# A change to a kernel

A Trainium2 kernel in raw Bass. Each change is traced through the code before it is run; then its result is given, and at the end why.

## The inputs

From the reference program:

~~~python
kernel_name = 'mk_adaln_d1_jaxref_r4_0a29e5'
_drawn_inputs = setup_inputs
def setup_inputs(seed: int=0):
    np.random.seed(seed)
    _w = jnp.asarray
    def _L0_attn_setup():
        import jax, jax.numpy as jnp
        import numpy as np
        B, C, L = (64, 128, 1024)
        key = jax.random.key(seed)
        x = jax.random.normal(key, (B, C, L), dtype=jnp.float32)
        return {'x': x}
    _L0_attn_in = _L0_attn_setup()
    def _L0_ffn_setup():
        import jax, jax.numpy as jnp
        import numpy as np
        D_MODEL = 1024
        D_FF = 2752
        key = jax.random.key(seed)
        k1, k2, k3, k4 = jax.random.split(key, 4)
        x = jax.random.normal(k1, (2, 512, D_MODEL), dtype=jnp.float32)
        W_gate = jax.random.normal(k2, (D_FF, D_MODEL), dtype=jnp.float32) * D_MODEL ** (-0.5)
        W_up = jax.random.normal(k3, (D_FF, D_MODEL), dtype=jnp.float32) * D_MODEL ** (-0.5)
        W_down = jax.random.normal(k4, (D_MODEL, D_FF), dtype=jnp.float32) * D_FF ** (-0.5)
        return {'x': x, 'W_gate': W_gate, 'W_up': W_up, 'W_down': W_down}
    _L0_ffn_in = _L0_ffn_setup()
    _L0_c = _w((lambda *s: np.random.randn(*s).astype(np.float32) * 0.05)(2, 1024))
    _L0_wmod = _w((lambda *s: np.random.randn(*s).astype(np.float32) * 0.05)(1024, 6 * 1024) * 1024 ** (-0.5))
    _d = {'L0_attn_x': _L0_attn_in['x'], 'L0_ffn_W_gate': _L0_ffn_in['W_gate'], 'L0_ffn_W_up': _L0_ffn_in['W_up'], 'L0_ffn_W_down': _L0_ffn_in['W_down'], 'L0_c': _L0_c, 'L0_wmod': _L0_wmod}
    _x0 = _d['L0_attn_x']
    _d['L0_attn_x'] = jax.random.normal(jax.random.fold_in(jax.random.key(seed), 1), (2, 2048, 1024), dtype=_x0.dtype)
    del _x0
    return _d
def setup_inputs(seed=0):
    import zlib
    import numpy as np
    out = dict(_drawn_inputs(seed))
    spreads = {}
    factors = {}
    for name, (base, spread) in spreads.items():
        noise = np.random.default_rng([zlib.crc32(name.encode()), seed]).standard_normal(out[name].shape)
        drawn = base * np.exp(spread * noise) if base else spread * noise
        out[name] = jnp.asarray(drawn.astype(out[name].dtype))
    for name, factor in factors.items():
        out[name] = (out[name] * factor).astype(out[name].dtype)
    return out
~~~

## The kernel

This version passes the check below. Parts that the changes do not touch are left out, as marked.

~~~python
import numpy as np
import concourse.bass as bass
from concourse import mybir
from concourse.alu_op_type import AluOpType as ALU
F32 = mybir.dt.float32
F32R = mybir.dt.float32r
ACT = mybir.ActivationFunctionType
P = 128
NB = 2
D = 1024
C = 2048
F = 2752
KD = D // P
CC = 256
T = NB * CC
NCH = C // CC
NPAIR = NCH // 2
NMOD = 6
FT = F // P
TAIL = F - FT * P
# ... lines 21 to 25 left out
GU = 2 * KD * P
GUT = KD * P
DN = HT * P
NGU = FT + 1
NDN = 2 * KD
NSLOT = NGU + NDN
P_DN0 = HALF0
P_GU1 = P_DN0 + KD
P_TAIL = P_GU1 + HALF1
P_DN1 = P_TAIL + 1
# ... lines 36 to 49 stand in the diff
def build(nc, x, wgu, wgut, wdn, cT, eye, wmod, out):
    base = (nc.sbuf_base + 63) // 64 * 64
    K = 1024
    def sb(name, shape, dt, at):
        return nc.alloc_sbuf_tensor_at(name, [P] + shape, dt, offset=base + at)
    xbuf = [sb("xbuf0", [2, KD, NB, CC], F32, 32 * K), sb("xbuf1", [2, KD, NB, CC], F32, 64 * K)]
    dbuf = [sb("dbuf0", [2, KD, NB, CC], F32, 96 * K), sb("dbuf1", [2, KD, NB, CC], F32, 0)]
    x2_next = sb("x2_next", [KD, NB, CC], F32, 0)
    h_next = sb("h_next", [KD, NB, CC], F32, 16 * K)
    h_hi = sb("h_hi", [HT, T], F32R, 32 * K)
    h_lo = sb("h_lo", [HT, T], F32R, 54 * K)
# ... lines 61 to 71 stand in the diff
    at = [180 * K]
    def small(name, shape, dt=F32):
        size = int(np.prod(shape)) * 4
        t = sb(name, shape, dt, at[0])
        at[0] += (size + 31) // 32 * 32
# ... lines 77 to 93 stand in the diff
    xs = small("xs", [5, KD])
    mod = small("mod", [NMOD, NB, KD])
    ca1 = small("ca1", [NB, KD])
    cb1 = small("cb1", [NB, KD])
    gate_a = small("gate_a", [2, NB, KD])
    gate_t = small("gate_t", [2, NB, KD])
    score = small("score", [NB, NB, KD])
    prob = small("prob", [NB, NB, KD])
# ... lines 102 to 116 stand in the diff
    sem = nc.alloc_semaphore
# ... lines 118 to 129 stand in the diff
    dve_chain, pool_chain, pool_passed = sem("dve_chain"), sem("pool_chain"), sem("pool_passed")
    raw_loaded = [sem(f"raw_loaded{r}") for r in range(2)]
    hi_ready, lo_ready, slot_done = sem("hi_ready"), sem("lo_ready"), sem("slot_done")
    gu_bank_free, y_bank_free = sem("gu_bank_free"), sem("y_bank_free")
    silu_done, h_hi_done, h_ready = sem("silu_done"), sem("h_hi_done"), sem("h_ready")
    xn_hi_ready, xn_ready = sem("xn_hi_ready"), sem("xn_ready")
# ... lines 136 to 143 stand in the diff
        return ap[:, None, :].broadcast_to([P, n, T])
    def tok(ap):
        return ap.rearrange("p k b c -> p k (b c)")
    def kind_of(p):
        if p < P_DN0:
            return "gu", p, GU
        if p < P_GU1:
            return "dn", p - P_DN0, DN
        if p < P_TAIL:
            return "gu", p - KD, GU
        if p == P_TAIL:
            return "tail", FT, GUT
        return "dn", p - P_DN1 + KD, DN
    STEPS = []
    for first, end in ((0, 2), (2, P_DN0), (P_DN0, P_GU1), (P_GU1, P_TAIL), (P_TAIL, P_DN1), (P_DN1, P_DN1 + 1), (P_DN1 + 1, NSLOT)):
# ... lines 159 to 163 left out
        for first, n, per in STEPS:
# ... lines 165 to 170 left out
    block = nc.Block()
    with block as block:
        @block.sync
        def _(sp):
            def load_part(w):
                if w >= WM_RING:
                    sp.wait_ge(mod_done, w - WM_RING + 1)
                sp.dma_start(wm[w % WM_RING][:], wmod[w]).then_inc(wm_loaded[w % WM_RING], 16)
            def load_pair(a):
                if a >= 2:
                    sp.wait_ge(centred, 4 * (a - 1))
                chunk = 2 * ((a + 1) % NPAIR)
                for h in range(2):
                    sp.dma_start(tok(xbuf[a % 2][:, h]), x[chunk + h].rearrange("p (k t) -> p k t", k=KD)).then_inc(
# ... lines 185 to 191 stand in the diff
                    load_part(w)
            for w in range(WM_RING * (NPAIR - 1), NPART):
                load_part(w)
            def load_slot(p, ahead, e):
                kind, n, size = kind_of(p % NSLOT)
                r = p % 2
                if not (isinstance(e, int) and e == 0 and isinstance(ahead, int) and p < 2):
                    sp.wait_ge(lo_ready, e * NSLOT + ahead + (p - 1))
                if kind == "gu":
                    src = wgu[bass.ds(ahead + n, 1), :, :]
                elif kind == "tail":
                    src = wgut[0:1, :, :]
# ... lines 204 to 214 stand in the diff
                sp.dma_start(out[bass.ds(e, 1), :, bass.ds((ahead + m) * T, T)].rearrange("o p t -> (o p) t"),
                             acc[:, bass.ds(ahead + m, 1), :, :].rearrange("p o b c -> p (o b c)")).then_inc(out_stored, 16)
            def chunk(e, last):
                def one(p, ahead):
# ... lines 219 to 222 left out
                    if p == 1 and not last:
                        sp.wait_ge(next_free, e + 1)
                        sp.dma_start(x2_next[:].rearrange("p k b c -> p (k b c)"),
                                     x[bass.ds(e + 1, 1), :, :].rearrange("o p w -> (o p) w")).then_inc(next_x, 16)
                        sp.dma_start(stat1.rearrange("p s t -> p (s t)"),
                                     stats_dram[bass.ds(e + 1, 1), :, :].rearrange("o s t -> o (s t)").broadcast_to(
                                         [P, 2 * T])).then_inc(next_stat, 16)
# ... lines 230 to 232 left out
                chunk(e, False)
            chunk(NCH - 1, True)
            sp.wait_ge(out_stored, 16 * KD * NCH)
        @block.gpsimd
# ... lines 237 to 259 stand in the diff
                def pause(sem_, value):
                    pool.wait_ge(sem_, value)
                    pool.sem_inc(pool_passed, 1)
                def link(ins):
                    ins.then_inc(pool_chain, 1)
                    count[0] += 1
                    pause(pool_chain, e * total + (chain0 + count[0]))
# ... lines 267 to 278 left out
                hk, xk = tok(h_next), tok(x2_next)
                for k in range(KD):
                    link(g.tensor_tensor(hk[:, k, :], xk[:, k, :], stat1[:, 0, :], ALU.subtract))
                    link(g.tensor_tensor(hk[:, k, :], hk[:, k, :], stat1[:, 1, :], ALU.mult))
                    for n in range(NB):
                        cols = slice(n * CC, (n + 1) * CC)
# ... lines 285 to 300 left out
                for k in range(KD):
# ... lines 302 to 304 left out
                    else:
                        link(g.tensor_tensor(pool_sq, hk[:, k, :], hk[:, k, :], ALU.mult))
                        ins = g.tensor_tensor(pool_acc, pool_acc, pool_sq, ALU.add)
# ... lines 308 to 321 left out
            pool.wait_ge(coef_ready, 1)
# ... lines 323 to 327 left out
            pool.wait_ge(out_stored, (NCH - 1) * 16 * KD)
            for k in range(KD):
                g.tensor_copy(tok(acc)[:, k, :], tok(x2_next)[:, k, :]).then_inc(acc_ready, 1)
        @block.scalar
# ... lines 332 to 345 stand in the diff
                    act.wait_ge(mean_mm, t * 4 + (2 * u + h + 3))
                    act.wait_ge(mean_saved[u], t * 16 + 16)
                    s.mul(mean[:, u, h, :], ps_mean[h], 1.0 / D).then_inc(mean_ready, 1)
                def save(u, which, rows, ready, saved):
                    act.wait_ge(ready, t * 4 + (2 * u + 4))
                    chunk = t * 4 + 2 if u == 0 else t * -4 + 4
                    s.dma_start(stats_dram[bass.ds(chunk, 2), which, :].rearrange("(o h) t -> o h t", o=1),
                                rows[0:1, u]).then_inc(saved[u], 16)
                def square(u, h, js):
# ... lines 355 to 371 stand in the diff
                            n = 2 * u * KD + NB * k + b
                            act.wait_ge(xhat_ready, t * (4 * KD) + (n + 1))
                            act.wait_ge(sqsum_done, t * (4 * KD) + (4 * KD + n - 1))
                            s.activation(junk_a[:, b], dbuf[u][:, :, k, b, :], ACT.Square,
# ... lines 376 to 421 stand in the diff
                act.wait_ge(raw_loaded[r], e * (8 * NSLOT) + 8 * ahead + (16 * (p // 2) + 16))
# ... lines 423 to 430 stand in the diff
                    kind, n, _ = kind_of(p)
                    if kind != "dn":
                        rows = P if kind == "gu" else TAIL
                        act.wait_ge(slot_done, e * NSLOT + ahead + (p + 1))
                        act.wait_ge(gu_bank_free, e * NGU + ahead + (n + 1))
                        s.activation(sg[n % 2][0:rows, :], ps_gate[n % 2][0:rows, :], ACT.Silu).then_inc(silu_done, 1)
                    if not (last and p + 2 >= NSLOT):
                        split_hi(p + 2, ahead, e)
                    if p == P_GU1 - 1 and not last:
                        act.wait_ge(stat2_mm, e * 2 + 1)
                        s.mul(mean2, ps_mean2, 1.0 / D).then_inc(mean2_ready, 1)
# ... lines 442 to 444 left out
                    if p == P_DN1 and not last:
                        act.wait_ge(h_next_ready, e + 1)
                        for k in range(KD):
                            s.copy(xn_hi[:, k, :], tok(h_next)[:, k, :]).then_inc(xn_hi_ready, 1)
# ... lines 449 to 451 left out
            chunk(NCH - 1, True)
        @block.vector
        def _(dve):
            v = nc.vector
# ... lines 456 to 476 stand in the diff
                                               rstd[:, u, :, b * CC:(b + 1) * CC], ALU.mult, ALU.mult,
                                               accum_out=part[:, u, b, k:k + 1]).then_inc(xhat_ready, 1)
                def cross(u, k):
                    n = KD * u + k
                    dve.wait_ge(xhat_ready, t * (4 * KD) + NB * (n + 1))
                    dve.wait_ge(cross_done, t * (2 * KD) + (2 * KD + n - 1))
                    v.tensor_tensor_reduce(junk_v[:, k % 2], dbuf[u][:, :, k, 0, :], dbuf[u][:, :, k, 1, :], 1.0, 0.0, ALU.mult,
                                           ALU.add, accum_out=part[:, u, 4, k:k + 1]).then_inc(cross_done, 1)
                centre(0, 0)
# ... lines 486 to 494 stand in the diff
                for u in range(2):
                    dve.wait_ge(rstd_ready, t * 4 + (2 * u + 4))
                    for k in range(KD):
# ... lines 498 to 505 stand in the diff
                ins.then_inc(dve_chain, 1)
# ... lines 507 to 523 stand in the diff
            link(v.tensor_tensor(xs[:], sums[:, 0], sums[:, 1], ALU.add))
            sa = mod[:, 0]
            w0, w1, w2, w3, w4 = (t_[:] for t_ in tmp)
# ... lines 527 to 543 left out
            for m in range(NB):
                ins = v.tensor_tensor(score[:, :, m], score[:, :, m], w0, ALU.subtract)
# ... lines 546 to 550 left out
            for m in range(NB):
                ins = v.tensor_tensor(prob[:, :, m], prob[:, :, m], w1, ALU.mult)
            link(ins)
            ga = gate_a[:, 0]
            for n in range(NB):
                v.scalar_tensor_tensor(att[:, n, n], prob[:, n, n], 1.0, ga[:, n], ALU.add, ALU.mult)
                ins = v.tensor_tensor(att[:, n, 1 - n], prob[:, n, 1 - n], ga[:, n], ALU.mult)
            link(ins)
            for n in range(NB):
                v.tensor_tensor(coef[:, 0, n], att[:, n, n], ca1[:, n], ALU.mult)
                v.tensor_tensor(coef[:, 1, n], att[:, n, 1 - n], ca1[:, 1 - n], ALU.mult)
                v.tensor_tensor(w2[:, n], att[:, n, n], sa[:, n], ALU.mult)
                ins = v.tensor_tensor(w3[:, n], att[:, n, 1 - n], sa[:, 1 - n], ALU.mult)
# ... lines 564 to 569 stand in the diff
                    ins = v.scalar_tensor_tensor(u_0[:, k, n, :], xhat_0[:, k, 1 - n, :], coef[:, 1, n, k:k + 1],
                                                 u_0[:, k, n, :], ALU.mult, ALU.add)
                link(ins)
# ... lines 573 to 587 stand in the diff
                    cols = slice(n * CC, (n + 1) * CC)
                    ins = v.scalar_tensor_tensor(xn_lo[:, k, cols], d_0[:, k, n, :], mod[:, 3, n, k:k + 1],
                                                 xn_hi[:, k, cols].bitcast(F32), ALU.add, ALU.subtract)
                ins.then_inc(xn_ready, 1)
# ... lines 592 to 613 stand in the diff
                    kind, n, _ = kind_of(p)
                    if kind == "gu":
                        i = n if n < HALF0 else n - HALF0
                        tile = bass.ds(ahead + i, 1)
                        dve.wait_ge(silu_done, e * NGU + ahead + (n + 1))
                        dve.wait_ge(h_ready, e * NGU + ahead + (n + 1))
                        v.tensor_tensor(prod[:], ps_up[n % 2], sg[n % 2][:], ALU.mult).then_inc(gu_bank_free, 1)
                        dve.wait_ge(gu_bank_free, e * NGU + ahead + (n + 3))
                        v.tensor_scalar(h_hi[:, tile, :].rearrange("p o t -> p (o t)"), prod[:], 1.0, None,
                                        ALU.mult).then_inc(h_hi_done, 1)
                        dve.wait_ge(h_hi_done, e * NGU + ahead + (n + 1))
# ... lines 625 to 637 left out
                    else:
# ... lines 639 to 642 left out
                        for b in range(NB):
                            tile = acc[:, bass.ds(ahead + m, 1), b, :].rearrange("p o c -> p (o c)")
                            ins = v.scalar_tensor_tensor(tile, ps_y[n % 2][:, b * CC:(b + 1) * CC],
# ... lines 646 to 652 left out
                    if p == P_DN1 and not last:
                        for k in range(KD):
                            dve.wait_ge(xn_hi_ready, e * KD + (KD + k + 1))
                            v.tensor_tensor(xn_lo[:, k, :], tok(h_next)[:, k, :], xn_hi[:, k, :].bitcast(F32),
                                            ALU.subtract).then_inc(xn_ready, 1)
# ... lines 658 to 662 left out
        def _(pe):
            mm = nc.tensor.matmul
            pe.wait_ge(ones_ready, 1)
# ... lines 666 to 691 stand in the diff
                    pe.wait_ge(x_loaded[u][h], t * 16 + 16)
                    pe.wait_ge(mean_ready, t * 4 + (i + 1))
                    for k in range(PRE, KD):
                        mm(ps_mean[h], ones[:], tok(xbuf[u][:, h])[:, k, :], start=k == PRE, stop=False)
# ... lines 696 to 737 stand in the diff
                pe.wait_ge(lo_ready, e * NSLOT + ahead + (p + 1))
                pe.wait_ge(gu_bank_free, e * NGU + ahead + (n + 1))
                for j, bank in enumerate((ps_gate[n % 2], ps_up[n % 2]) if kind == "gu" else (ps_gate[n % 2],)):
# ... lines 741 to 748 left out
            def down(p, ahead, e):
                _, n, _ = kind_of(p)
                half = n // KD
                r = p % 2
                bank = ps_y[n % 2]
# ... lines 754 to 796 left out
def kernel(L0_attn_x, L0_ffn_W_gate, L0_ffn_W_up, L0_ffn_W_down, L0_c, L0_wmod):
# ... lines 798 to 805 left out
    halves = [np.stack(blocks[:HALF0]), np.stack(blocks[HALF0:])]
    dn = np.stack([h.reshape(HT, P, KD, P).transpose(2, 1, 0, 3) for h in halves])
    arrays = {
        "x": chunks_of(xin),
        "wgu": np.ascontiguousarray(gu).reshape(FT, P, GU),
# ... lines 811 to 817 stand in the diff
    args = [nc.dram_tensor(n, a.shape, mybir.dt.from_np(a.dtype), kind="ExternalInput").ap() for n, a in arrays.items()]
    out = nc.dram_tensor("out", (NCH, P, KD * T), F32, kind="ExternalOutput").ap()
    build(nc, *args, out)
# ... lines 821 to 823 left out
~~~

## The check

Each version is built for the chip and then run in the instruction-level simulator with its race detector on. The run must end, and the outputs must be finite and agree with the reference within bounds. A version can fail by a data race, a semaphore race, a deadlock, NaN or inf, wrong values, a read of memory that it has not written, or a refusal by the build. The simulator fills memory that was never written with NaN and refuses most reads of bytes that still belong to an earlier tile.

## Change 1, to the kernel above

~~~diff
--- before.py
+++ after.py
@@ -36,14 +36,17 @@
 assert NSLOT == P_DN1 + KD and NSLOT % 2 == 0 and NGU % 2 == 0
 WPART = 256
 NPART = NMOD * D // WPART
-LPP = WPART // P
 WM_RING = 3
-WM_BODY = 6
-TSL = T // P
+BLOCK = 512
+NCOL = BLOCK // P
+GROUP = [6, 6, 8, 4]
+FIRST = [sum(GROUP[:i]) for i in range(len(GROUP))]
+ROWS = [n * WPART // BLOCK * NB for n in GROUP]
 SQ_PER = 2
 NSQ = KD // SQ_PER
-PRE = KD // 2
-assert NPAIR % 2 == 0 and WM_BODY % WM_RING == 0 and WM_BODY * NPAIR // 2 * 2 == NPART and NMOD % 2 == 0
+PRE = 6
+SQ_PRE = 3
+assert NPAIR == 4 and sum(GROUP) == NPART and 2 * WPART == BLOCK and GROUP[0] == GROUP[1] == 2 * WM_RING
 EPS = 1e-5
 GATE_MIN = 0.25
 SCORE_SCALE = float(np.float32(1.0) / np.sqrt(np.float32(C)))
@@ -61,11 +64,12 @@
     xn_hi = sb("xn_hi", [KD, T], F32R, 76 * K)
     xn_lo = sb("xn_lo", [KD, T], F32R, 92 * K)
     acc = sb("acc", [KD, NB, CC], F32, 108 * K)
-    wm = [sb(f"wm{r}", [KD, WPART], F32, (128 + 8 * r) * K) for r in range(WM_RING)]
-    w_hi = [sb(f"w_hi{r}", [GU], F32R, (124 + 8 * r) * K) for r in range(2)]
-    w_lo = [sb(f"w_lo{r}", [GU], F32R, (140 + 8 * r) * K) for r in range(2)]
-    w_raw = [sb(f"w_raw{r}", [GU], F32, (156 + 8 * r) * K) for r in range(2)]
-    mean = sb("mean", [2, 2, T], F32, 164 * K)
+    w_hi = [sb(f"w_hi{r}", [GU], F32R, (124 + 24 * r) * K) for r in range(2)]
+    w_lo = [sb(f"w_lo{r}", [GU], F32R, (132 + 24 * r) * K) for r in range(2)]
+    w_raw = [sb(f"w_raw{r}", [GU], F32, (140 + 24 * r) * K) for r in range(2)]
+    mean = sb("mean", [2, 2, T], F32, 128 * K)
+    sq_pair = sb("sq_pair", [2, T], F32, 136 * K)
+    wm = [sb(f"wm{r}", [KD, WPART], F32, (148 + 8 * r) * K) for r in range(WM_RING)]
     sq = sb("sq", [2, SQ_PER, T], F32, 172 * K)
     sg = [sb(f"sg{r}", [T], F32, (172 + 2 * r) * K) for r in range(2)]
     prod = sb("prod", [T], F32, 176 * K)
@@ -77,17 +81,13 @@
         return t
     presum = small("presum", [2, T])
     rstd = small("rstd", [2, 2, T])
-    scratch = small("scratch", [2, T])
+    std = small("std", [2, T])
     junk_a = small("junk_a", [2, 2, CC])
     junk_v = small("junk_v", [2, 2, CC])
     ones = small("ones", [P])
-    ident = small("ident", [P])
-    std_col = small("std_col", [2, 2, TSL])
-    r_col = small("r_col", [2, 2, TSL])
-    std2_col = small("std2_col", [TSL])
-    r2_col = small("r2_col", [TSL])
+    eye_t = small("eye_t", [max(ROWS)])
     ct = small("ct", [KD, NB])
-    silu_c = small("silu_c", [KD, NB])
+    silu_pad = small("silu_pad", [KD, 2 * max(ROWS) - NB])
     eps_t = small("eps_t", [1])
     part = small("part", [2, 5, KD])
     sums = small("sums", [2, 5, KD])
@@ -102,15 +102,16 @@
     tmp = [small(f"tmp{i}", [NB, KD]) for i in range(5)]
     att = small("att", [NB, NB, KD])
     coef = small("coef", [3, NB, KD])
+    mod_rows = [presum[:, i, :] for i in range(2)]
     pool_u, pool_v = presum[:, 0, :], presum[:, 1, :]
-    pool_acc, pool_sq = scratch[:, 0, :], scratch[:, 1, :]
+    pool_acc, pool_sq = std[:, 0, :], std[:, 1, :]
     stat1 = junk_a[:].rearrange("p r h c -> p r (h c)")
     mean2, std2, rstd2 = rstd[:, 0, 0, :], rstd[:, 0, 1, :], rstd[:, 1, 0, :]
     x_0, xhat_0, u_0, d_0 = xbuf[1][:, 0], dbuf[1][:, 0], xbuf[0][:, 0], xbuf[0][:, 1]
     assert base + at[0] <= nc.sbuf_usable_end, (base + at[0], nc.sbuf_usable_end)
     ps = nc.alloc_psum_tensor("ps", [P, 8, T], F32)
-    ps_mean, ps_rstd = [ps[:, 0, :], ps[:, 1, :]], [ps[:, 2, :], ps[:, 3, :]]
-    ps_mod, ps_var = [ps[:, 4, :], ps[:, 5, :]], [ps[:, 6, 0:TSL], ps[:, 7, 0:TSL]]
+    ps_mean, ps_var = [ps[:, 0, :], ps[:, 1, :]], [ps[:, 6, :], ps[:, 7, :]]
+    ps_rows, ps_mod = [ps[:, 4, :], ps[:, 5, :], ps[:, 3, :], ps[:, 5, :]], [ps[:, 2, :], ps[:, 4, :], ps[:, 2, :]]
     ps_gate, ps_up, ps_y = [ps[:, 0, :], ps[:, 1, :]], [ps[:, 2, :], ps[:, 3, :]], [ps[:, 4, :], ps[:, 5, :]]
     ps_mean2, ps_var2 = ps[:, 6, :], ps[:, 7, :]
     stats_dram = nc.dram_tensor("stats", [NCH, 2, T], F32, kind="Internal").ap()
@@ -118,12 +119,14 @@
     c_loaded, eye_loaded, eps_ready, ones_ready = sem("c_loaded"), sem("eye_loaded"), sem("eps_ready"), sem("ones_ready")
     x_loaded = [[sem(f"x_loaded{u}{h}") for h in range(2)] for u in range(2)]
     presum_ready, mean_mm, mean_ready = sem("presum_ready"), sem("mean_mm"), sem("mean_ready")
-    centred, sq_ready, sq_used = sem("centred"), sem("sq_ready"), sem("sq_used")
-    std_ready, r_col_ready, rstd_mm, rstd_ready = sem("std_ready"), sem("r_col_ready"), sem("rstd_mm"), sem("rstd_ready")
+    centred, sq_ready, sq_added = sem("centred"), sem("sq_ready"), sem("sq_added")
+    sq_pair_used, sum_done = sem("sq_pair_used"), sem("sum_done")
+    std_ready, rstd_ready = sem("std_ready"), sem("rstd_ready")
     mean_saved, rstd_saved = ([sem(f"{w}_saved{u}") for u in range(2)] for w in ("mean", "rstd"))
     xhat_ready, sqsum_done, cross_done = sem("xhat_ready"), sem("sqsum_done"), sem("cross_done")
     wm_loaded = [sem(f"wm_loaded{r}") for r in range(WM_RING)]
-    silu_ready, mod_done = sem("silu_ready"), sem("mod_done")
+    silu_zeroed, silu_ready, mod_done = sem("silu_zeroed"), sem("silu_ready"), sem("mod_done")
+    rows_copied, mod_ready = sem("rows_copied"), sem("mod_ready")
     sums_ready = sem("sums_ready")
     shifted, exp_done, coef_ready = sem("shifted"), sem("exp_done"), sem("coef_ready")
     u0_ready, x20_ready, d20_ready, t20_ready = sem("u0_ready"), sem("x20_ready"), sem("d20_ready"), sem("t20_ready")
@@ -136,8 +139,7 @@
     next_free, next_x, next_stat = sem("next_free"), sem("next_x"), sem("next_stat")
     acc_ready, out_stored = sem("acc_ready"), sem("out_stored")
     sum2_ready, sq2_ready, stat2_mm = sem("sum2_ready"), sem("sq2_ready"), sem("stat2_mm")
-    mean20_mm, std20_ready, r20_ready, rstd20_mm = (
-        sem("mean20_mm"), sem("std20_ready"), sem("r20_ready"), sem("rstd20_mm"))
+    sq20_ready, sq20_used, mean20_mm, std20_ready = sem("sq20_ready"), sem("sq20_used"), sem("mean20_mm"), sem("std20_ready")
     mean2_ready, std2_ready, rstd2_ready, h_next_ready = (
         sem("mean2_ready"), sem("std2_ready"), sem("rstd2_ready"), sem("h_next_ready"))
     def bc(ap, n):
@@ -185,7 +187,7 @@
                         x_loaded[a % 2][h], 16)
             load_pair(0)
             sp.dma_start(ct[:], cT).then_inc(c_loaded, 16)
-            sp.dma_start(ident[:], eye).then_inc(eye_loaded, 16)
+            sp.dma_start(eye_t[0:max(ROWS), :], eye).then_inc(eye_loaded, 16)
             for a in range(1, NPAIR):
                 load_pair(a)
                 for w in range(WM_RING * (a - 1), WM_RING * a):
@@ -204,11 +206,12 @@
                 else:
                     src = wdn[bass.ds(ahead + n, 1), :, :]
                 sp.dma_start(w_raw[r][:, 0:size], src.rearrange("o p w -> (o p) w")).then_inc(raw_loaded[r], 16)
+            load_slot(0, 0, 0)
+            sp.wait_ge(mod_done, NPART)
+            load_slot(1, 0, 0)
             for u in range(2):
                 sp.wait_ge(mean_saved[u], 16 + 16 * (NPAIR // 2))
                 sp.wait_ge(rstd_saved[u], 16 + 16 * (NPAIR // 2))
-            load_slot(0, 0, 0)
-            load_slot(1, 0, 0)
             def store(p, ahead, e):
                 m = p - P_DN1
                 sp.wait_ge(y_bank_free, e * NDN + ahead + (2 + KD + m + 1))
@@ -237,23 +240,39 @@
         def _(pool):
             g = nc.gpsimd
             g.memset(ones[:], 1.0).then_inc(ones_ready, 1)
-            per_half = PRE - 1
+            g.memset(silu_pad[:], 0.0).then_inc(silu_zeroed, 1)
+            pool.sem_inc(sq_added, 1)
+            links_of = PRE - 2
             with pool.Fori(0, NPAIR // 2) as t:
-                for u in range(2):
-                    for h in range(2):
-                        done = t * (4 * (per_half - 1)) + (2 * u + h) * (per_half - 1)
-                        pool.wait_ge(x_loaded[u][h], t * 16 + 16)
-                        pool.wait_ge(mean_mm, t * 4 + (2 * u + h + 1))
-                        xk = tok(xbuf[u][:, h])
-                        for k in range(1, PRE):
-                            ins = g.tensor_tensor(presum[:, h, :], xk[:, 0, :] if k == 1 else presum[:, h, :], xk[:, k, :],
-                                                  ALU.add)
-                            if k < PRE - 1:
-                                ins.then_inc(pool_chain, 1)
-                                pool.wait_ge(pool_chain, done + k)
-                            else:
-                                ins.then_inc(presum_ready, 1)
-            chain0 = NPAIR * 2 * (per_half - 1)
+                def presums(u, h):
+                    i = 2 * u + h
+                    pool.wait_ge(x_loaded[u][h], t * 16 + 16)
+                    pool.wait_ge(mean_mm, t * 4 + (i + 1))
+                    xk = tok(xbuf[u][:, h])
+                    for k in range(1, PRE):
+                        ins = g.tensor_tensor(presum[:, h, :], xk[:, 0, :] if k == 1 else presum[:, h, :], xk[:, k, :], ALU.add)
+                        if k < PRE - 1:
+                            ins.then_inc(pool_chain, 1)
+                            pool.wait_ge(pool_chain, t * (4 * links_of) + (i * links_of + k))
+                        else:
+                            ins.then_inc(presum_ready, 1)
+                def add_squares(u, h):
+                    i = 2 * u + h
+                    for j in range(SQ_PRE):
+                        m = i * SQ_PRE + j
+                        pool.wait_ge(sq_ready, t * (4 * NSQ) + (i * NSQ + j + 1))
+                        pool.wait_ge(sq_pair_used, t * (4 * SQ_PRE) + (m + 1))
+                        g.tensor_tensor(sq_pair[:, m % 2, :], sq[:, j % 2, 0, :], sq[:, j % 2, 1, :], ALU.add).then_inc(
+                            sq_added, 1)
+                presums(0, 0)
+                presums(0, 1)
+                presums(1, 0)
+                add_squares(0, 0)
+                presums(1, 1)
+                add_squares(0, 1)
+                add_squares(1, 0)
+                add_squares(1, 1)
+            chain0 = NCH * links_of
             def chunk(e, first):
                 count = [0]
                 total = chunk_links
@@ -332,14 +351,14 @@
         def _(act):
             s = nc.scalar
             act.wait_ge(c_loaded, 16)
-            s.activation(silu_c[:], ct[:], ACT.Silu).then_inc(silu_ready, 1)
+            act.wait_ge(silu_zeroed, 1)
+            s.activation(silu_pad[:, :, max(ROWS) - NB:max(ROWS)], ct[:], ACT.Silu).then_inc(silu_ready, 1)
             act.wait_ge(eps_ready, 1)
             for u in range(2):
                 act.sem_inc(mean_saved[u], 16)
                 act.sem_inc(rstd_saved[u], 16)
             act.sem_inc(mean_ready, 2)
             act.sem_inc(std_ready, 2)
-            act.sem_inc(rstd_ready, 2)
             act.sem_inc(sqsum_done, 4 * KD)
             with act.Fori(0, NPAIR // 2) as t:
                 def copy_mean(u, h):
@@ -355,17 +374,17 @@
                     i = 2 * u + h
                     for j in js:
                         act.wait_ge(centred, t * 8 + (2 * i + j * 2 // NSQ + 1))
-                        act.wait_ge(sq_used, t * (4 * NSQ) + (i * NSQ + j + 1))
+                        if j == 1:
+                            act.wait_ge(sum_done, t * 4 + (i + 1))
+                        else:
+                            act.wait_ge(sq_added, t * (4 * SQ_PRE) + (i * SQ_PRE + max(0, j - 1) + 1))
                         s.activation(sq[:, j % 2], tok(dbuf[u][:, h])[:, j * SQ_PER:(j + 1) * SQ_PER, :], ACT.Square).then_inc(
                             sq_ready, 1)
                 def root(u, h):
-                    act.wait_ge(sq_used, t * (4 * NSQ) + ((2 * u + h + 1) * NSQ + 2))
-                    s.activation(std_col[:, u, h], ps_var[h], ACT.Sqrt, bias=eps_t[:, 0:1], scale=1.0 / D).then_inc(
-                        std_ready, 1)
-                def spread(u, h):
-                    act.wait_ge(rstd_mm, t * 4 + (2 * u + h + 1))
-                    act.wait_ge(rstd_saved[u], t * 16 + 16)
-                    s.copy(rstd[:, u, h, :], ps_rstd[h]).then_inc(rstd_ready, 1)
+                    i = 2 * u + h
+                    act.wait_ge(sum_done, t * 4 + (i + 2))
+                    act.wait_ge(rstd_ready, t * 4 + (i + 1))
+                    s.activation(std[:, h, :], ps_var[h], ACT.Sqrt, bias=eps_t[:, 0:1], scale=1.0 / D).then_inc(std_ready, 1)
                 def square_sums(u, ks):
                     for k in ks:
                         for b in range(NB):
@@ -376,46 +395,36 @@
                                          accum_out=part[:, u, 2 + b, k:k + 1]).then_inc(sqsum_done, 1)
                 first, second = range(NSQ // 2), range(NSQ // 2, NSQ)
                 copy_mean(0, 0)
-                for u, h in ((0, 0), (0, 1), (1, 0), (1, 1)):
-                    square(u, h, first)
-                    if h == 0:
-                        copy_mean(u, 1)
-                        save(u, 0, mean, mean_ready, mean_saved)
-                    elif u == 0:
-                        copy_mean(1, 0)
-                    else:
-                        spread(0, 0)
-                        spread(0, 1)
-                    square(u, h, second)
-                    root(u, h)
+                square(0, 0, first)
+                copy_mean(0, 1)
+                save(0, 0, mean, mean_ready, mean_saved)
+                square(0, 0, second)
+                square(0, 1, first)
+                copy_mean(1, 0)
+                root(0, 0)
+                square(0, 1, second)
+                square(1, 0, first)
+                copy_mean(1, 1)
+                save(1, 0, mean, mean_ready, mean_saved)
+                root(0, 1)
+                square(1, 0, second)
+                square(1, 1, first)
+                root(1, 0)
+                square(1, 1, second)
+                root(1, 1)
                 save(0, 1, rstd, rstd_ready, rstd_saved)
-                square_sums(0, range(KD // 2))
-                spread(1, 0)
-                spread(1, 1)
+                square_sums(0, range(KD))
                 save(1, 1, rstd, rstd_ready, rstd_saved)
-                square_sums(0, range(KD // 2, KD))
                 square_sums(1, range(KD))
+            def copy_rows(i):
+                act.wait_ge(mod_done, FIRST[i] + GROUP[i])
+                if i >= 2:
+                    act.wait_ge(mod_ready, i - 1)
+                s.copy(mod_rows[i % 2][0:ROWS[i], :], ps_rows[i][0:ROWS[i], :]).then_inc(rows_copied, 1)
+            copy_rows(0)
+            copy_rows(1)
             act.wait_ge(shifted, 1)
             s.activation(prob[:], score[:], ACT.Exp).then_inc(exp_done, 1)
-            act.wait_ge(coef_ready, 1)
-            for k in range(KD):
-                for n in range(NB):
-                    ins = s.activation(u_0[:, k, n, :], xhat_0[:, k, n, :], ACT.Identity,
-                                       bias=coef[:, 2, n, k:k + 1], scale=coef[:, 0, n, k:k + 1])
-                ins.then_inc(u0_ready, 1)
-            for j in range(NSQ):
-                n = NCH * NSQ + j
-                act.wait_ge(d20_ready, 1 + j * 2 // NSQ)
-                act.wait_ge(sq_used, n + 1)
-                s.activation(sq[:, j % 2], tok(d_0)[:, j * SQ_PER:(j + 1) * SQ_PER, :], ACT.Square).then_inc(sq_ready, 1)
-            act.wait_ge(sq_used, (NCH + 1) * NSQ + 2)
-            s.activation(std2_col[:], ps_var[1], ACT.Sqrt, bias=eps_t[:, 0:1], scale=1.0 / D).then_inc(std20_ready, 1)
-            for k in range(KD):
-                act.wait_ge(t20_ready, k + 1)
-                for n in range(NB):
-                    ins = s.activation(xn_hi[:, k, n * CC:(n + 1) * CC], d_0[:, k, n, :], ACT.Identity,
-                                       bias=mod[:, 3, n, k:k + 1])
-                ins.then_inc(xn_hi_ready, 1)
             def split_hi(p, ahead, e):
                 _, _, size = kind_of(p % NSLOT)
                 r = p % 2
@@ -423,8 +432,30 @@
                 if p >= 2:
                     act.wait_ge(slot_done, e * NSLOT + ahead + (p - 1))
                 s.copy(w_hi[r][:, 0:size], w_raw[r][:, 0:size]).then_inc(hi_ready, 1)
-            act.wait_ge(mod_done, NPART)
+            act.wait_ge(coef_ready, 1)
+            for k in range(KD):
+                for n in range(NB):
+                    ins = s.activation(u_0[:, k, n, :], xhat_0[:, k, n, :], ACT.Identity,
+                                       bias=coef[:, 2, n, k:k + 1], scale=coef[:, 0, n, k:k + 1])
+                ins.then_inc(u0_ready, 1)
+            for u in range(2):
+                act.wait_ge(mean_saved[u], 16 + 16 * (NPAIR // 2))
             split_hi(0, 0, 0)
+            copy_rows(2)
+            for j in range(NSQ):
+                act.wait_ge(d20_ready, 1 + j * 2 // NSQ)
+                if j >= 2:
+                    act.wait_ge(sq20_used, j - 1)
+                s.activation(sq[:, j % 2], tok(d_0)[:, j * SQ_PER:(j + 1) * SQ_PER, :], ACT.Square).then_inc(sq20_ready, 1)
+            act.wait_ge(sq20_used, NSQ)
+            s.activation(std2, ps_var2, ACT.Sqrt, bias=eps_t[:, 0:1], scale=1.0 / D).then_inc(std20_ready, 1)
+            for k in range(KD):
+                act.wait_ge(t20_ready, k + 1)
+                for n in range(NB):
+                    ins = s.activation(xn_hi[:, k, n * CC:(n + 1) * CC], d_0[:, k, n, :], ACT.Identity,
+                                       bias=mod[:, 3, n, k:k + 1])
+                ins.then_inc(xn_hi_ready, 1)
+            copy_rows(3)
             split_hi(1, 0, 0)
             def chunk(e, last):
                 def one(p, ahead):
@@ -456,21 +487,23 @@
             v.memset(eps_t[:], EPS).then_inc(eps_ready, 1)
             v.memset(sums[:], 0.0).then_inc(sums_ready, 1)
             v.memset(part[:], 0.0).then_inc(sums_ready, 1)
+            dve.sem_inc(rstd_ready, 2)
             dve.sem_inc(cross_done, 2 * KD)
             dve.wait_ge(sums_ready, 2)
             with dve.Fori(0, NPAIR // 2) as t:
-                def centre(u, h, halves=(0, 1)):
+                def centre(u, h):
                     i = 2 * u + h
                     dve.wait_ge(mean_ready, t * 4 + (i + 3))
                     dve.wait_ge(sqsum_done, t * (4 * KD) + 2 * KD * (u + 1))
                     dve.wait_ge(cross_done, t * (2 * KD) + KD * (u + 1))
-                    for q in halves:
+                    for q in range(2):
                         ks = slice(q * KD // 2, (q + 1) * KD // 2)
                         v.tensor_tensor(tok(dbuf[u][:, h])[:, ks], tok(xbuf[u][:, h])[:, ks], bc(mean[:, u, h, :], KD // 2),
                                         ALU.subtract).then_inc(centred, 1)
                 def invert(u, h):
                     dve.wait_ge(std_ready, t * 4 + (2 * u + h + 3))
-                    v.reciprocal(r_col[:, u, h], std_col[:, u, h]).then_inc(r_col_ready, 1)
+                    dve.wait_ge(rstd_saved[u], t * 16 + 16)
+                    v.reciprocal(rstd[:, u, h, :], std[:, h, :]).then_inc(rstd_ready, 1)
                 def normalise(u, k):
                     for b in range(NB):
                         v.scalar_tensor_tensor(dbuf[u][:, :, k, b, :], dbuf[u][:, :, k, b, :], 1.0,
@@ -486,9 +519,8 @@
                 centre(0, 1)
                 centre(1, 0)
                 invert(0, 0)
-                centre(1, 1, (0,))
+                centre(1, 1)
                 invert(0, 1)
-                centre(1, 1, (1,))
                 dve.wait_ge(sums_ready, t + 2)
                 v.tensor_tensor(sums[:], sums[:], part[:], ALU.add).then_inc(sums_ready, 1)
                 dve.wait_ge(sums_ready, t + 3)
@@ -498,8 +530,8 @@
                         normalise(u, k)
                         if k:
                             cross(u, k - 1)
-                        if u == 0 and k in (1, 2):
-                            invert(1, k - 1)
+                        if u == 0 and k in (2, 4):
+                            invert(1, (k - 2) // 2)
                     cross(u, KD - 1)
             links = [0]
             def link(ins):
@@ -507,17 +539,20 @@
                 links[0] += 1
                 dve.wait_ge(dve_chain, links[0])
             half = NMOD // 2
-            def modulation(j):
-                scale1 = (ca1, cb1)[j]
-                dve.wait_ge(mod_done, (j + 1) * NPART // 2)
-                link(v.tensor_copy(mod[:, half * j:half * (j + 1)],
-                                   ps_mod[j][:, 0:half * KD * NB].rearrange("p (i k b) -> p i b k", i=half, k=KD)))
-                v.tensor_scalar(scale1[:], mod[:, half * j + 1], 1.0, None, ALU.add)
+            def take(turned, bank, rows, first, last):
+                dve.wait_ge(mod_ready, turned)
+                columns = bank[:, 0:NCOL * rows].rearrange("p (c i b n) -> p i n b c", c=NCOL, b=D // BLOCK, n=NB)
+                for i in range(first, last):
+                    ins = v.tensor_copy(mod[:, i].rearrange("p n (b c) -> p n b c", c=NCOL), columns[:, i - first])
+                link(ins)
+            def gate(j):
                 link(v.tensor_scalar(gate_t[:, j], mod[:, half * j + 2], 0.0, 2.0, ALU.is_ge, ALU.mult))
                 link(v.tensor_scalar(gate_t[:, j], gate_t[:, j], -1.0, None, ALU.add))
                 link(v.tensor_tensor(gate_a[:, j], mod[:, half * j + 2], gate_t[:, j], ALU.mult))
                 link(v.scalar_tensor_tensor(gate_a[:, j], gate_a[:, j], GATE_MIN, gate_t[:, j], ALU.max, ALU.mult))
-            modulation(0)
+            take(2, ps_mod[0], ROWS[0] + ROWS[1], 0, half)
+            v.tensor_scalar(ca1[:], mod[:, 1], 1.0, None, ALU.add)
+            gate(0)
             dve.wait_ge(sqsum_done, (NPAIR + 2) * 2 * KD)
             dve.wait_ge(cross_done, (NPAIR + 2) * KD)
             link(v.tensor_tensor(sums[:], sums[:], part[:], ALU.add))
@@ -564,6 +599,12 @@
             link(ins)
             v.tensor_tensor(coef[:, 2], w2, w3, ALU.add).then_inc(coef_ready, 1)
             dve.wait_ge(coef_ready, 1)
+            def split_lo(p, ahead, e):
+                _, _, size = kind_of(p % NSLOT)
+                r = p % 2
+                dve.wait_ge(hi_ready, e * NSLOT + ahead + (p + 1))
+                v.tensor_tensor(w_lo[r][:, 0:size], w_raw[r][:, 0:size], w_hi[r][:, 0:size].bitcast(F32),
+                                ALU.subtract).then_inc(lo_ready, 1)
             for k in range(KD):
                 dve.wait_ge(u0_ready, k + 1)
                 for n in range(NB):
@@ -573,15 +614,18 @@
                 v.tensor_tensor(acc[:, k], u_0[:, k], x_0[:, k], ALU.add).then_inc(x20_ready, 1)
             dve.wait_ge(x20_ready, KD)
             v.nop().then_inc(next_free, 1)
-            modulation(1)
             dve.wait_ge(mean20_mm, 1)
             for q in range(2):
                 ks = slice(q * KD // 2, (q + 1) * KD // 2)
                 v.scalar_tensor_tensor(tok(d_0)[:, ks], bc(ps_mean2, KD // 2), -1.0 / D, tok(acc)[:, ks], ALU.mult,
                                        ALU.add).then_inc(d20_ready, 1)
+            take(3, ps_mod[1], ROWS[2], half, half + 2)
+            link(v.tensor_scalar(cb1[:], mod[:, half + 1], 1.0, None, ALU.add))
+            split_lo(0, 0, 0)
             dve.wait_ge(std20_ready, 1)
-            v.reciprocal(r2_col[:], std2_col[:]).then_inc(r20_ready, 1)
-            dve.wait_ge(rstd20_mm, 1)
+            for u in range(2):
+                dve.wait_ge(rstd_saved[u], 16 + 16 * (NPAIR // 2))
+            link(v.reciprocal(rstd2, std2))
             def low(k):
                 dve.wait_ge(xn_hi_ready, k + 1)
                 for n in range(NB):
@@ -592,22 +636,17 @@
             for k in range(KD):
                 for n in range(NB):
                     ins = v.scalar_tensor_tensor(d_0[:, k, n, :], d_0[:, k, n, :], cb1[:, n, k:k + 1],
-                                                 ps_rstd[0][:, n * CC:(n + 1) * CC], ALU.mult, ALU.mult)
+                                                 rstd2[:, n * CC:(n + 1) * CC], ALU.mult, ALU.mult)
                 ins.then_inc(t20_ready, 1)
                 if k:
                     low(k - 1)
             low(KD - 1)
+            take(4, ps_mod[2], ROWS[3], half + 2, 2 * half)
+            gate(1)
             dve.sem_inc(gu_bank_free, 2)
             dve.sem_inc(y_bank_free, 2)
             dve.sem_inc(h_ready, 1)
             dve.sem_inc(acc_ready, KD)
-            def split_lo(p, ahead, e):
-                _, _, size = kind_of(p % NSLOT)
-                r = p % 2
-                dve.wait_ge(hi_ready, e * NSLOT + ahead + (p + 1))
-                v.tensor_tensor(w_lo[r][:, 0:size], w_raw[r][:, 0:size], w_hi[r][:, 0:size].bitcast(F32),
-                                ALU.subtract).then_inc(lo_ready, 1)
-            split_lo(0, 0, 0)
             split_lo(1, 0, 0)
             def chunk(e, last):
                 def one(p, ahead):
@@ -666,26 +705,22 @@
             pe.wait_ge(silu_ready, 1)
             pe.wait_ge(eye_loaded, 16)
             pe.sem_inc(mean_mm, 2)
-            pe.sem_inc(sq_used, 2)
-            def modulate(r, bank, col):
-                for l in range(LPP):
-                    for k in range(KD):
-                        ins = mm(bank[:, bass.ds(col + l * NB, NB)], wm[r][:, k, l * P:(l + 1) * P], silu_c[:, k, :],
-                                 start=k == 0, stop=k == KD - 1)
+            pe.sem_inc(sq_pair_used, 2)
+            pe.sem_inc(sum_done, 1)
+            def modulate(r, bank, j, group):
+                rows, block, cols = ROWS[group], j // 2, slice(j % 2 * WPART, (j % 2 + 1) * WPART)
+                start = max(ROWS) - NB - block * NB
+                for k in range(KD):
+                    ins = mm(bank[0:rows, cols], silu_pad[:, k, start:start + rows], wm[r][:, k, :],
+                             start=j == k == 0, stop=j == GROUP[group] - 1 and k == KD - 1)
                 ins.then_inc(mod_done, 1)
-            def sum_squares(bank, t, i):
-                for j in range(NSQ):
-                    pe.wait_ge(sq_ready, t * (4 * NSQ) + (i * NSQ + j + 1))
-                    for k in range(SQ_PER):
-                        for c in range(TSL):
-                            ins = mm(bank[:, c:c + 1], sq[:, j % 2, k, c * P:(c + 1) * P], ones[:, 0:1],
-                                     start=j == k == c == 0, stop=j == NSQ - 1 and k == SQ_PER - 1 and c == TSL - 1)
-                    ins.then_inc(sq_used, 1)
-                return ins
-            def spread(bank, col):
-                for c in range(TSL):
-                    ins = mm(bank[:, c * P:(c + 1) * P], col[:, c:c + 1].broadcast_to([P, P]), ident[:], start=True, stop=True)
-                return ins
+            def turn(group, bank, rows, at):
+                pe.wait_ge(rows_copied, group + 1)
+                n = ROWS[group]
+                for c in range(NCOL):
+                    ins = mm(bank[:, c * rows + at:c * rows + at + n], mod_rows[group % 2][0:n, c * P:(c + 1) * P],
+                             eye_t[0:n, 0:n], start=True, stop=True)
+                ins.then_inc(mod_ready, 1)
             with pe.Fori(0, NPAIR // 2) as t:
                 def means(u, h):
                     i = 2 * u + h
@@ -696,42 +731,52 @@
                     pe.wait_ge(presum_ready, t * 4 + (i + 1))
                     mm(ps_mean[h], ones[:], presum[:, h, :], start=False, stop=True).then_inc(mean_mm, 1)
                 def variances(u, h):
-                    pe.wait_ge(std_ready, t * 4 + (2 * u + h + 1))
-                    sum_squares(ps_var[h], t, 2 * u + h)
-                def rows(u):
-                    for h in range(2):
-                        i = 2 * u + h
-                        pe.wait_ge(r_col_ready, t * 4 + (i + 1))
-                        pe.wait_ge(rstd_ready, t * 4 + (i + 1))
-                        spread(ps_rstd[h], r_col[:, u, h]).then_inc(rstd_mm, 1)
-                def parts(j0):
-                    for j in range(j0, j0 + WM_BODY // 3):
-                        pe.wait_ge(wm_loaded[j % WM_RING], t * (16 * (WM_BODY // WM_RING)) + (16 * (j // WM_RING) + 16))
-                        modulate(j % WM_RING, ps_mod[0], t * (WM_BODY * LPP * NB) + j * LPP * NB)
+                    i = 2 * u + h
+                    pe.wait_ge(std_ready, t * 4 + (i + 1))
+                    for j in range(SQ_PRE):
+                        m = i * SQ_PRE + j
+                        pe.wait_ge(sq_added, t * (4 * SQ_PRE) + (m + 2))
+                        mm(ps_var[h], ones[:], sq_pair[:, m % 2, :], start=j == 0, stop=False).then_inc(sq_pair_used, 1)
+                    pe.wait_ge(sq_ready, t * (4 * NSQ) + (i + 1) * NSQ)
+                    mm(ps_var[h], ones[:], sq[:, 1, 0, :], start=False, stop=False)
+                    mm(ps_var[h], ones[:], sq[:, 1, 1, :], start=False, stop=True).then_inc(sum_done, 1)
+                def parts(first):
+                    bank = ps[:, bass.ds(t + 4, 1), :].rearrange("p o c -> p (o c)")
+                    for j in range(first, first + 2):
+                        pe.wait_ge(wm_loaded[j % WM_RING], t * 32 + (16 * (j // WM_RING) + 16))
+                        modulate(j % WM_RING, bank, j, 0)
                 means(0, 0)
                 means(0, 1)
+                means(1, 0)
                 variances(0, 0)
-                means(1, 0)
+                means(1, 1)
+                parts(0)
                 variances(0, 1)
-                means(1, 1)
-                rows(0)
-                parts(0)
+                parts(2)
                 variances(1, 0)
                 variances(1, 1)
-                parts(WM_BODY // 3)
-                rows(1)
-                parts(2 * WM_BODY // 3)
-            with pe.Fori(0, NPART // 2 // WM_RING) as t:
-                for r in range(WM_RING):
-                    pe.wait_ge(wm_loaded[r], t * 16 + (16 * (NPART // 2 // WM_RING) + 16))
-                    modulate(r, ps_mod[1], t * (WM_RING * LPP * NB) + r * LPP * NB)
+                parts(4)
+            def parts(group, js):
+                for j in js:
+                    w = FIRST[group] + j
+                    pe.wait_ge(wm_loaded[w % WM_RING], 16 * (w // WM_RING) + 16)
+                    modulate(w % WM_RING, ps_rows[group], j, group)
+            parts(2, range(GROUP[2] // 2))
+            turn(0, ps_mod[0], ROWS[0] + ROWS[1], 0)
+            turn(1, ps_mod[0], ROWS[0] + ROWS[1], ROWS[0])
+            parts(2, range(GROUP[2] // 2, GROUP[2]))
             for k in range(KD):
                 pe.wait_ge(x20_ready, k + 1)
                 ins = mm(ps_mean2, ones[:], tok(acc)[:, k, :], start=k == 0, stop=k == KD - 1)
             ins.then_inc(mean20_mm, 1)
-            sum_squares(ps_var[1], NPAIR // 2, 0)
-            pe.wait_ge(r20_ready, 1)
-            spread(ps_rstd[0], r2_col[:]).then_inc(rstd20_mm, 1)
+            turn(2, ps_mod[1], ROWS[2], 0)
+            for j in range(NSQ):
+                pe.wait_ge(sq20_ready, j + 1)
+                for k in range(SQ_PER):
+                    ins = mm(ps_var2, ones[:], sq[:, j % 2, k, :], start=j == k == 0, stop=j == NSQ - 1 and k == SQ_PER - 1)
+                ins.then_inc(sq20_used, 1)
+            parts(3, range(GROUP[3]))
+            turn(3, ps_mod[2], ROWS[3], 0)
             def gate_up(p, ahead, e):
                 kind, n, _ = kind_of(p)
                 r = p % 2
@@ -811,7 +856,7 @@
         "wgut": np.ascontiguousarray(gut).reshape(1, P, GUT),
         "wdn": np.ascontiguousarray(dn).reshape(NDN, P, DN),
         "cT": np.ascontiguousarray(c.reshape(NB, KD, P).transpose(2, 1, 0)),
-        "eye": np.eye(P, dtype=np.float32),
+        "eye": np.eye(max(ROWS), dtype=np.float32),
         "wmod": np.ascontiguousarray(wmod.reshape(KD, P, NPART, WPART).transpose(2, 1, 0, 3)),
     }
     nc = bacc.Bacc("TRN2", target_bir_lowering=False, num_devices=1)
~~~

### Trace

1. Hunks in order.
- Constants: GROUP [6,6,8,4], FIRST [0,6,12,20], ROWS [6,6,8,4], PRE 6, SQ_PRE 3.
- Layout: wm, mean, w_* move and sq_pair is added. Smalls: `std`, `eye_t`, `silu_pad` replace the columns, `ident`, `silu_c` and `scratch`.
- Banks: ps_var 6, 7; ps_rows 4, 5, 3, 5; ps_mod 2, 4, 2. Semaphores: sq_added, sq_pair_used, sum_done, rows_copied, mod_ready, sq20_*.
- SP: slot 0 is loaded early, slot 1 after mod_done 24, then the saved waits.
- Pool: presums of six tiles, plus pair sums of squares.
- ACT: squares, a full-width root, row copies, and std2 written directly.
- DVE: full-width reciprocals, `take`, `gate`, an earlier split_lo(0).
- PE: row-form modulation, `turn`, ones-matmul variances. Host: an 8x8 eye.

2. Space. In KiB: mean 128-136, sq_pair 136-140, w_raw0 140-148, wm 148-172, sq 172-180. w_hi0 is 124-132, w_lo0 132-140, w_hi1 148-156, w_lo1 156-164, w_raw1 164-172. w_raw0 overlaps none of the early buffers, so its load without a wait is safe. w_raw1 covers wm2 and follows `sp.wait_ge(mod_done, NPART)`. The large smalls are 4+8+4+4+4 KiB, and the growth elsewhere is small.

3. Does a square overwrite sq too early? sq_added and sum_done start at 1. With i=0, j=0 and j=1 wait for 1, j=2 for 2 (pair 0 added) and j=3 for 3 (pair 1 added). With i=1, j=0 waits for sq_added 4 (pair 2 of i=0) and j=1 for sum_done 2 (direct reads of sq[1] over). With t=1, i=0 the targets are 13 and 5, again the ends of the preceding group. Each covers the last reader.

4. sq_pair: for m the pool waits for m+1 with an initial 2, so m-1 matmuls have finished and the last user, m-2, is among them. PE waits for m+2 against an initial 1, hence pair m is written. PE then waits for sq_ready (i+1)*4 for the direct half. Roots wait for sum_done i+2 and rstd_ready i+1 (initial 2), so std[h] has been inverted. Bank reuse waits for std_ready i+1. These close.

5. Deadlock inside the loop? PE means(1,1) needs presum_ready 4. Pool reaches it after add_squares(0,0), which needs squares from centre(0,0) and `sq_pair_used` 3 from variances(0,0), which stands before means(1,1). ACT square(1,0,first) at j=1 needs sum_done 3 from variances(0,1), which follows parts(0), with wm 0 and 1 loaded. parts(2) needs parts 2 and 3; part 3 follows load_pair(2), whose need is centred 4, reached early. invert(0,0) follows centre(1,0), whose copy_mean(1,0) precedes root(0,0) on ACT. No cycle appears.

6. Modulation. Pad width is 14 with silu at columns 6:8. Block b starts at 6-2b, so the live row pair is 2b: block 0 slices 6:12, block 2 slices 2:8 for six rows, and block 3 of group 2 slices 0:8. Only j=k=0 has start. The Trainium skill's PSUM page states that this clears the written bits of the whole bank in that quadrant, so columns 256:512 are overwritten on first touch and later blocks add, with zeros in other rows. No other group opens in that bank meanwhile: loop banks are 4, then 5, against 0, 1, 6, 7. Values come out right.

7. Turning. Output column c*12 + 6g + row matches `(c i b n)` with i=3, b=2, n=2; group 2 has 8 = 2x2x2 and group 3 has 4 = 1x2x2. Bank 4 is reused by turn(2) after rows_copied 3, bank 5 by parts(3) after rows_copied 2, bank 2 by turn(3) after x20_ready, which follows DVE's first take. mod_rows[0] is rewritten after mod_ready 1 and mod_rows[1] after mod_ready 2. Rows 0:6 and 0:8 of eye_t lie in what the DMA writes.

8. Tail order. ACT: u_0, mean_saved, split_hi(0), copy_rows(2), squares. PE: parts(2), turns 0 and 1, rest of parts(2), mean20, turn(2), sq20, parts(3), turn(3). DVE: d20, take(3), split_lo(0), std20. turn(2) needs copy_rows(2), which needs mod_done 20, already issued. SP waits for 24 with slot 0 loaded before. No cycle. w_hi0 over mean 128-132 is guarded on ACT by `act.wait_ge(mean_saved[u], 16 + 16 * (NPAIR // 2))`, and the readers of dbuf0 end before coef_ready.

9. New writer of rstd bytes. `mean2, std2, rstd2 = rstd[:, 0, 0, :], rstd[:, 0, 1, :], rstd[:, 1, 0, :]`, and the setup now writes `s.activation(std2, ps_var2, ACT.Sqrt, ...)`. Formerly this result went to std2_col, separate memory. One reader of rstd[0:1, 0] is the DMA of `save(0, 1, rstd, rstd_ready, rstd_saved)` at t=1, which raises rstd_saved[0] from 32 to 48. Does ACT learn of 48 before the write?

10. ACT's own waits after that save: rstd_ready, xhat_ready and sqsum_done, mod_done 6 and 12, shifted, coef_ready, mean_saved 48, raw_loaded, mod_done 20 and mod_ready 1, d20_ready, sq20_used. None is rstd_saved. mean_saved belongs to other DMAs, issued before the rstd ones. Issuing the save from ACT gives no completion: the skill's DMA page makes the full completion semaphore the only ordering available to a kernel author.

11. Can order arrive through another engine? PE never waits on rstd_saved. DVE's in-loop wait is `t * 16 + 16`, so at t=1 it sees only 32, the save of t=0. DVE's wait for 48 stands after `dve.wait_ge(std20_ready, 1)`, so it follows the ACT write; it guards rstd2 in rstd[:, 1, 0], and not std2. SP waits for 48 only after mod_done 24, and PE's parts(3) come after sq20_used, with nothing from SP beyond slot 0 feeding back to ACT. Pool is not on the path to d20_ready or sq20_used. The DMA read of partition 0 of rstd[:, 0, 1] and the ACT write to it are therefore unordered on every path printed. The time between them is long, yet it is time alone.

12. Remaining: rstd2's write has its wait for 48 on DVE. Pool's reuse of presum in chunks against mod_rows rests partly on left-out lines; the printed next_x and next_stat loads stand in SP's chunk, and the left-out waits are not guessed.

13. Weighing: arithmetic, banks and loop counts close, and no hang appears. The forecast is a data race between the last save of rstd[0] to DRAM and ACT's write of std2, since the guard for 48 sits on DVE after the write. A happens-before detector reports it however far apart the two fall; one that looks only at overlap in time could miss it.

Verdict before the run: it fails with a data race (chance of passing: 13 in 100).

### Result

The version deadlocked.

~~~text
DeadlockException: Deadlock detected!
simulate(): machine quiescent with 44 timeline(s) still parked — deadlock:
  core 0 I-161: parked on SemWait { wait: SyncWait { sync_type: semaphore, id: 130, ant_name: Some("mod_done"), wait_mode: sem_ge_imm, wait_value: Some(21), wait_reg: None }, receive_overhead_ns: 0 }
  core 0 I-2025: parked on SemWait { wait: SyncWait { sync_type: semaphore, id: 144, ant_name: Some("raw_loaded0"), wait_mode: sem_ge_imm, wait_value: Some(16), wait_reg: None }, receive_overhead_ns: 8 }
  core 0 I-2883: parked on SemWait { wait: SyncWait { sync_type: semaphore, id: 132, ant_name: Some("mod_ready"), wait_mode: sem_ge_imm, wait_value: Some(3), wait_reg: None }, receive_overhead_ns: 7 }
  core 0 I-4133: parked on SemWait { wait: SyncWait { sync_type: semaphore, id: 131, ant_name: Some("rows_copied"), wait_mode: sem_ge_imm, wait_value: Some(3), wait_reg: None }, receive_overhead_ns: 29 }
[cut]
~~~

## Trying a fix

In the message, SP is parked on mod_done 21, ACT on raw_loaded0 16, DVE on mod_ready 3 and PE on rows_copied 3; the rest is cut. SP's part 23 waits for 23 - 3 + 1 = 21 and stands before `load_slot(0, 0, 0)`. Group 2 ends at count 20, and part 20 runs only after PE's turn(2), which needs copy_rows(2). The change put `split_hi(0, 0, 0)` before copy_rows(2), so ACT needs slot 0 first: a cycle. Slot 0 must be issued after part 22 and before part 23; w_raw0 overlaps no early buffer, and moving this load keeps the early split. Slot 1 rightly stays behind 24. Steps 9 to 11 also name an unguarded write of std2; ACT needs rstd_saved[0] at 48 before it, so that wait is added.

~~~diff
--- before.py
+++ after.py
@@ -193,5 +193,5 @@
                 for w in range(WM_RING * (a - 1), WM_RING * a):
                     load_part(w)
-            for w in range(WM_RING * (NPAIR - 1), NPART):
+            for w in range(WM_RING * (NPAIR - 1), NPART - 1):
                 load_part(w)
             def load_slot(p, ahead, e):
@@ -208,4 +208,5 @@
                 sp.dma_start(w_raw[r][:, 0:size], src.rearrange("o p w -> (o p) w")).then_inc(raw_loaded[r], 16)
             load_slot(0, 0, 0)
+            load_part(NPART - 1)
             sp.wait_ge(mod_done, NPART)
             load_slot(1, 0, 0)
@@ -449,4 +450,5 @@
                 s.activation(sq[:, j % 2], tok(d_0)[:, j * SQ_PER:(j + 1) * SQ_PER, :], ACT.Square).then_inc(sq20_ready, 1)
             act.wait_ge(sq20_used, NSQ)
+            act.wait_ge(rstd_saved[0], 16 + 16 * (NPAIR // 2))
             s.activation(std2, ps_var2, ACT.Sqrt, bias=eps_t[:, 0:1], scale=1.0 / D).then_inc(std20_ready, 1)
             for k in range(KD):
~~~

Part 22 needs only mod_done 20, which PE reaches before turn(2). Slot 0 then lands, ACT goes on to copy_rows(2), and parts(3) raise the count to 21 for part 23. The added ACT wait reaches 16 + 32 = 48 from saves already issued, so it closes no cycle. No space or total changes. The remaining risk is a race or wrong value later in the setup or in left-out chunk lines, hidden by the deadlock. Chance of passing: 77 in 100.

The patched version passed the check.

The run confirms that the cycle is gone; the patched version was not run on a chip. The patch cures it: part 23 now queues behind slot 0, and the changed order otherwise stays. "Slot 0 must be issued after part 22" is false: slot 0 has no wait and a free buffer, so any earlier place also serves. The ACT wait for `rstd_saved[0]` was not tested alone; DVE's later wait for index 0 is now redundant, that for index 1 is needed.

## Why change 1 failed

The rule comes from the code and the message: each queue stops at its wait, and here each missing increment stands behind another queue's wait. Before the change, PE's second modulation loop waited only on `wm_loaded`, and ACT met `act.wait_ge(mod_done, NPART)` before `split_hi(0, 0, 0)`, so PE could raise `mod_done` to 24 without slot 0.

A chip would be harmed too: the Trainium skill's page on debugging hangs names an unsatisfiable set of semaphore waits as a cause of hangs. That hang is not run.

The trace in hindsight. Step 8 went wrong. It says "SP waits for 24 with slot 0 loaded before. No cycle." It checked the explicit `sp.wait_ge(mod_done, NPART)` after slot 0 and left out the waits inside `load_part` that stand before it. The same step's PE list puts only 20 parts before `turn(2)`, and its ACT list puts `split_hi(0)` before `copy_rows(2)`, so those links of the cycle were already written down. Step 13's "no hang appears" falls with it, and so does the verdict that the run would end in a data race. Step 1's "slot 0 is loaded early" holds only against the saved waits, since the loads of parts 9 to 23, with their waits, still stand before it.

The missing order on `std2` in steps 9 to 11 stands by the printed code, but no run shows it: the first run deadlocked, and the patched version has ACT wait for `rstd_saved[0]` before it writes `std2`.

To carry over. When a change puts a new consumer between groups of a ring-fed stream, expand the waits inside the loader helper for every call queued ahead of a load that the consumer needs, directly or through another engine, and compare them with the count the consumer engine can reach before it needs that load.
